# A change to a kernel

A Trainium2 kernel in raw Bass. Each change is traced through the code before it is run; then its result is given, and at the end why.

## The inputs

From the reference program:

~~~python
kernel_name = 'mk_prb_d2_jaxref_r4_c51c51'
~~~

The reference program's inputs, by name, type and shape:

~~~text
L0_attn_x: float32 [4, 2048, 256]
L0_attn_causal_mask: bool [1, 1, 512, 512]
L0_attn_W_qkv: float32 [256, 768]
L0_attn_W_out: float32 [256, 256]
L0_ffn_weight: float32 [256, 256]
L0_ffn_alpha: float32 [1]
L0_ffn_bias: float32 [256]
L1_attn_Wq: float32 [256, 256]
L1_attn_bq: float32 [256]
L1_attn_Wk: float32 [256, 64]
L1_attn_bk: float32 [64]
L1_attn_Wv: float32 [256, 64]
L1_attn_bv: float32 [64]
L1_attn_Wo: float32 [256, 256]
L1_attn_bo: float32 [256]
L1_ffn_gate_w: float32 [256, 8]
L1_ffn_Wu: float32 [8, 256, 64]
L1_ffn_Wv: float32 [8, 256, 64]
L1_ffn_Wo: float32 [8, 64, 256]
~~~

## The kernel

This version passes the check below. Parts that the changes do not touch are left out, as marked.

~~~python
from contextlib import ExitStack
import concourse.bass as bass
from concourse import mybir
F32 = mybir.dt.float32
BF16 = mybir.dt.bfloat16
U32 = mybir.dt.uint32
ALU = mybir.AluOpType
ACT = mybir.ActivationFunctionType
AX_X = mybir.AxisListType.X
P = 128
B, S, D = 4, 2048, 256
H, HD = 16, 16
KV = 4
G = H // KV
E, R = 8, 64
ER = E * R
C = D // P
TILES = S // P
W = 2
PAIRS = TILES // W
QB = 512
QT = S // QB
RB = QB // P
KC = S // P
UNITS = QT * KV * G
SUBS = KC * G
PARTS = 6
ROWS = PARTS * HD
MROW = ROWS
HB = 32
QKV1 = D + 2 * KV * HD
EPS_LN = 1e-5
EPS_DEN = 1e-6
LOADS = 17
CONSTS = 9
def two_layers(nc, x, W_qkv, W_out, W_tern, alpha, bias0, Wq, bq, Wk, bk, Wv, bv, Wo, bo, gate_w, Wu, Wve, Woe, out):
    ctx = ExitStack()
    with ctx:
        def sb(name, shape, dt=F32):
            return ctx.enter_context(nc.sbuf_tensor(name, shape, dt))
        def sem(name):
            return ctx.enter_context(nc.semaphore(name))
        bank = [ctx.enter_context(nc.psum_tensor(f"bank{i}", [P, 512], F32)) for i in range(8)]
        wqkv = sb("wqkv", [P, C, 3 * D])
        wout0 = sb("wout0", [P, C, D])
        tern_t = sb("tern_t", [P, C, D])
        w1 = sb("w1", [P, C, QKV1 + E])
        wu = sb("wu", [P, C, ER])
        wve = sb("wve", [P, C, ER])
        wout1 = sb("wout1", [P, C, D])
        woe = sb("woe", [P, ER // P, D])
        bias0_row = sb("bias0_row", [P, D])
        bo_row = sb("bo_row", [P, D])
        bias1_row = sb("bias1_row", [P, QKV1 + E])
        minus_half = sb("minus_half", [P, 1])
        minus_one = sb("minus_one", [P, RB])
        eps_ln = sb("eps_ln", [P, 1])
        carry = sb("carry", [P, 2 * W])
        carry_v = sb("carry_v", [P, 1])
        spare = sb("spare", [P, 13])
        eps_rows = sb("eps_rows", [P, 1])
        alpha_col = sb("alpha_col", [P, 1])
        ones = sb("ones", [P, P])
        tsum = sb("tsum", [P, 1])
        delta = sb("delta", [P, 2])
        ident = sb("ident", [P, P])
# ... lines 67 to 70 left out
        expert_no = sb("expert_no", [P, E])
# ... lines 72 to 75 left out
        def per_tile(name, shape, dt=F32):
            return [sb(f"{name}{j}", shape, dt) for j in range(W)]
        xin = per_tile("xin", [P, D])
        x1 = per_tile("x1", [P, D])
        st6 = per_tile("st6", [P, 6])
        mv = per_tile("mv", [P, 2])
        rstd = per_tile("rstd", [P, 1])
        xn = per_tile("xn", [P, D])
        xnT = per_tile("xnT", [P, C, P])
        phiqT = per_tile("phiqT", [P, C, P])
        phik = per_tile("phik", [P, C, P])
# ... lines 87 to 91 left out
        xn2T = per_tile("xn2T", [P, C, P])
        qkv = per_tile("qkv", [P, QKV1 + E])
        top8 = per_tile("top8", [P, 8])
        top8i = per_tile("top8i", [P, 8], U32)
        top8f = per_tile("top8f", [P, 8])
        gt = per_tile("gt", [P, 8])
        rden = per_tile("rden", [P, H])
        g1 = per_tile("g1", [P, E])
        g2 = per_tile("g2", [P, E])
        phikT = [xn[j][:].rearrange("p (c q) -> p c q", c=C) for j in range(W)]
# ... lines 102 to 108 left out
        NQK = D + KV * HD
# ... lines 110 to 131 left out
        s_x_in = [sem(f"s_x_in{j}") for j in range(W)]
        s_st_out = [sem(f"s_st_out{j}") for j in range(W)]
        def bk_(j, i):
            return bank[4 * j + i][:]
        S_BANK, MX_BANK, O_BANK, MISC_BANK = (0, 1), (2, 3, 4, 5), 6, 7
        AV_AFTER, MAXIMA_AFTER = 1, ((0,), (), (), (1, 2, 3))
        OUT_AT, TURN_AT, PROJ_AT, SHIFT_AT = 1, (3, 4), (7, 8, 9, 11), (2, 6, 10, 14)
        PROBS_RING, S_RING, MX_RING, UNIT_RING = 2, 2, 4, 2
        LEAD = G + 1
        BU = KV * G
        def unit_at(rel, qt):
            return (rel // G) % KV, rel % G, qt + rel // BU
        def tile_numbers(eng, b, p):
            return [eng.snap(b * TILES + p * W + (j + 1)) for j in range(W)]
# ... lines 146 to 186 left out
        def _(pool):
# ... lines 188 to 222 left out
            pool.wait_ge(s["w_all"], 16 * LOADS)
            with pool.Fori(0, B) as b:
                g.memset(state[0][:], 0.0).then_inc(s["state"], 1)
                with pool.Fori(0, PAIRS) as p:
                    n = tile_numbers(pool, b, p)
                    tile0 = pool.snap(p * W)
                    for j in range(W):
                        pool.wait_ge(s["mv"], n[j])
                        g.tensor_tensor(rstd[j][:], mv[j][:, 1:2], eps_ln[:], ALU.add).then_inc(s["veps"], 1)
                    for j in range(W):
                        pool.wait_ge(s["veps"], n[j])
                        g.tensor_tensor(rstd[j][:], rstd[j][:], minus_half[:], ALU.pow).then_inc(s["rstd"], 1)
                    for j in range(W):
                        pool.wait_ge(s["xn"], n[j])
                        g.tensor_tensor(x1[j][:], xin[j][:], bias0_row[:], ALU.add).then_inc(s["xb"], 1)
                    for half in range(C):
                        for j in range(W):
                            if half == 0:
                                pool.wait_ge(s["phiq"], n[j])
                            else:
                                pool.wait_ge(s["at_ps"], (n[0] - 1) * 4 + (2 * j + 2))
                            g.tensor_tensor(phiqx3[j], phiqT[j][:, half, :].unsqueeze(1).broadcast_to([P, 8, P]),
                                            head_rows[:].unsqueeze(2).broadcast_to([P, 8, P]), ALU.mult
# ... lines 246 to 250 left out
                    pool.wait_ge(s["ot_ps"], n[0])
                    g.tensor_tensor(state[0][:], state[1][:], osb[1][:], ALU.add).then_inc(s["state"], 1)
                    for j in range(W):
                        pool.wait_ge(s["mv2"], n[j])
                        g.tensor_tensor(rstd[j][:], mv[j][:, 1:2], eps_ln[:], ALU.add).then_inc(s["veps2"], 1)
                    for j in range(W):
                        pool.wait_ge(s["veps2"], n[j])
                        g.tensor_tensor(rstd[j][:], rstd[j][:], minus_half[:], ALU.pow).then_inc(s["rstd2"], 1)
                    for j in range(W):
                        pool.wait_ge(s["xn2"], n[j])
                        g.tensor_tensor(x1[j][:], x1[j][:], bo_row[:], ALU.add).then_inc(s["x1b"], 1)
                    for j in range(W):
# ... lines 263 to 279 left out
                        pool.wait_ge(s["gw"], n[j])
                        sv = su[j].rearrange("p (e r) -> p e r", e=E)
                        g.tensor_tensor(sv, sv, g1[j][:].unsqueeze(2).broadcast_to([P, E, R]), ALU.mult).then_inc(s["sg"], 1)
                def shift(unit, i):
                    u1 = pool.snap(unit + 1)
                    pool.wait_ge(s["mmax"], u1)
                    pool.wait_ge(s["mT_ps"], u1)
                    g.tensor_tensor(mtok[i][:, :, 0:1], mmax[i][:].unsqueeze(2), minus_one[:].unsqueeze(2), ALU.mult).then_inc(s["m1"], 1)
                    pool.wait_ge(s["m1"], u1)
                    g.tensor_tensor(mrest[:].unsqueeze(2), mmax[i][:].unsqueeze(2), mtok[i][:, :, 0:1], ALU.add
                                    ).then_inc(s["mrest"], 1)
                    pool.wait_ge(s["mrest"], u1)
                    g.tensor_tensor(mtok[i][:, :, 1:2], mrest[:].unsqueeze(2), minus_one[:].unsqueeze(2), ALU.mult).then_inc(s["m2"], 1)
                def block_pool(qt, last):
                    base = (b * QT + qt) * BU
                    for rel in range(LEAD, LEAD + BU):
                        if not (last and rel >= BU):
                            shift(base + rel, rel % 2)
# ... lines 298 to 303 left out
        def _(act):
# ... lines 305 to 307 left out
            act.wait_ge(s["const"], CONSTS)
            act.wait_ge(s["eps_rows"], 1)
            with act.Fori(0, B) as b:
                with act.Fori(0, PAIRS) as p:
                    n = tile_numbers(act, b, p)
                    for j in range(W):
                        act.wait_ge(s["xnT_ps"], n[j])
                        a.activation(xnT[j][:], bk_(j, 0)[:, 0:D].rearrange("p (c q) -> p c q", c=C), ACT.Copy
                                     ).then_inc(s["xnT"], 1)
                    for j in range(W):
                        act.wait_ge(s["q_ps"], n[j])
                        a.activation(phiqT[j][:], bk_(j, 1)[:, 0:D].rearrange("p (c q) -> p c q", c=C), ACT.Relu, scale=-1.0
                                     ).then_inc(s["negq"], 1)
# ... lines 321 to 326 left out
                        a.activation(phik[j][:], phik[j][:], ACT.Exp, scale=-1.0).then_inc(s["expk"], 1)
                        a.activation(vaug[j][:, :, 0:HD], bk_(j, 2)[:, D:2 * D].rearrange("p (h d) -> p h d", d=HD), ACT.Copy
                                     ).then_inc(s["vaug"], 1)
                    for j in range(W):
                        act.wait_ge(s["phikT_ps"], n[j])
                        a.activation(phikT[j], bk_(j, 0)[:, 0:D].rearrange("p (c q) -> p c q", c=C), ACT.Copy
                                     ).then_inc(s["phikT"], 1)
                    for j in range(W):
                        act.wait_ge(s["ot_ps"], n[j])
# ... lines 336 to 342 left out
                        act.wait_ge(s["xn2T_ps"], n[j])
                        a.activation(xn2T[j][:], bk_(j, 1)[:, 0:D].rearrange("p (c q) -> p c q", c=C), ACT.Copy
                                     ).then_inc(s["xn2T"], 1)
                    for j in range(W):
                        act.wait_ge(s["u_ps"], n[j])
                        a.activation(eu[j], bk_(j, 3), ACT.Tanh, scale=0.5).then_inc(s["tu"], 1)
                    for j in range(W):
# ... lines 350 to 356 left out
                    for j in range(W):
                        act.wait_ge(s["dv"], n[j])
                        a.activation(gt[j][:, 1:2], gt[j][:, 0:1], ACT.Exp).then_inc(s["edv"], 1)
                    for j in range(W):
                        act.wait_ge(s["sT_ps"], n[j])
                        a.activation(sT[j], bk_(j, 3).rearrange("p (c q) -> p c q", q=P), ACT.Copy).then_inc(s["sT"], 1)
                def shift_rows(unit, g, h, qt):
                    act.wait_ge(s["mT_ps"], unit + (1 + UNIT_RING))
                    a.activation(qaug[MROW:P, G * g + h, bass.ds(qt * QB, QB)],
                                 bank[MISC_BANK][MROW:P, 0:QB // 2].bitcast(BF16), ACT.Copy).then_inc(s["mT"], 1)
                def turn(blk, half):
                    act.wait_ge(s["turn_ps"], blk * 2 + (half + 1))
                    a.activation(on1T[:, 2 * half:2 * half + 2, :, :],
                                 bank[MISC_BANK][:].rearrange("p (r c q) -> p r c q", r=2, c=C), ACT.Copy).then_inc(s["turn"], 1)
# ... lines 371 to 402 left out
        def _(dve):
# ... lines 404 to 426 left out
            dve.wait_ge(s["const"], CONSTS)
            v.reduce_sum(eps_rows[:], eps_pick[:], AX_X).then_inc(s["eps_rows"], 1)
            v.memset(spare[:, 0:1], 0.0).then_inc(s["xb"], W)
            v.memset(spare[:, 1:2], 0.0).then_inc(s["probs"], S_RING)
            v.memset(spare[:, 2:3], 0.0).then_inc(s["av"], PROBS_RING)
            v.memset(spare[:, 3:4], 0.0).then_inc(s["mx"], MX_RING)
            v.memset(spare[:, 4:5], 0.0).then_inc(s["m2"], UNIT_RING)
# ... lines 434 to 438 left out
            for j in range(W):
                v.memset(spare[:, 6 + j:7 + j], 0.0).then_inc(s_st_out[j], 16)
            dve.wait_ge(s["w_all"], 16 * LOADS)
            def norm(j, n, src, k):
                sfx = "" if k == 1 else "2"
                return sfx
            with dve.Fori(0, B) as b:
                with dve.Fori(0, PAIRS) as p:
                    n = tile_numbers(dve, b, p)
                    pair = dve.snap(b * PAIRS + p + 1)
                    tok = [dve.snap(p * (W * P) + j * P) for j in range(W)]
                    def layer_norm(src, st, m, r, done, ready):
                        for j in range(W):
                            ready(j)
                            v.bn_stats(st6[j][:], src[j][:]).then_inc(s[st], 1)
                        dve.wait_ge(s[st], n[W - 1])
                        v.memset(carry_v[:], 0.0)
                        for j in range(W):
                            v.bn_aggr(mv[j][:], st6[j][:]).then_inc(s[m], 1)
                        for j in range(W):
                            dve.wait_ge(s[r], n[j])
                            v.tensor_scalar(xn[j][:], src[j][:], mv[j][:, 0:1], rstd[j][:], ALU.subtract, ALU.mult
                                            ).then_inc(s[done], 1)
                    for j in range(W):
                        dve.wait_ge(s_st_out[j], (b * (TILES // W) + 1) * 16)
                    layer_norm(xin, "st", "mv", "rstd", "xn", lambda j: dve.wait_ge(s_x_in[j], pair * 16))
                    for j in range(W):
                        dve.wait_ge(s["expq"], n[j])
                        v.scalar_tensor_tensor(out=phiqT[j][:].rearrange("p c q -> p (c q)"), in0=bk_(j, 1)[:, 0:D], scalar=1.0,
# ... lines 468 to 471 left out
                        v.scalar_tensor_tensor(out=phik[j][:].rearrange("p c q -> p (c q)"), in0=bk_(j, 2)[:, 0:D], scalar=1.0,
                                               in1=phik[j][:].rearrange("p c q -> p (c q)"), op0=ALU.add, op1=ALU.max
                                               ).then_inc(s["phik"], 1)
                    for j in range(W):
                        dve.wait_ge(s["u0_ps"], n[j])
                        v.tensor_tensor(osb[j][:].rearrange("p (c h e) -> p c h e", c=C, h=8),
                                        bk_(j, 3).rearrange("p (c h e) -> p c h e", c=C, h=8),
# ... lines 479 to 488 left out
                        dve.wait_ge(s["den_ps"], n[j])
                        o = bk_(j, 2).rearrange("p (h e) -> p h e", e=HB)
                        v.reciprocal(rden[j][:].unsqueeze(2), o[:, :, HD:HD + 1]).then_inc(s["rden"], 1)
                    for j in range(W):
                        dve.wait_ge(s["rden"], n[j])
                        v.tensor_tensor(on0[j], bk_(j, 2).rearrange("p (h e) -> p h e", e=HB)[:, :, 0:HD],
                                        rden[j][:].unsqueeze(2).broadcast_to([P, H, HD]), ALU.mult).then_inc(s["on"], 1)
                    for j in range(W):
                        dve.wait_ge(s["y0_ps"], n[j])
                        dve.wait_ge(s["xb"], n[j] + W)
                        v.tensor_tensor(x1[j][:], x1[j][:], bk_(j, 0)[:, 0:D], ALU.add).then_inc(s["x1"], 1)
                    layer_norm(x1, "st2", "mv2", "rstd2", "xn2", lambda j: dve.wait_ge(s["x1"], n[j]))
                    for j in range(W):
                        dve.wait_ge(s["prj_ps"], n[j])
                        v.tensor_tensor(qkv[j][:], bk_(j, 2)[:, 0:QKV1 + E], bias1_row[:], ALU.add).then_inc(s["qkv"], 1)
# ... lines 504 to 524 left out
                        v.tensor_copy(top8f[j][:], top8i[j][:]).then_inc(s["topf"], 1)
# ... lines 526 to 530 left out
                        dve.wait_ge(s["edv"], n[j])
                        v.tensor_scalar(gt[j][:, 2:3], gt[j][:, 1:2], 1.0, 2.0, ALU.add, ALU.mult).then_inc(s["gsum"], 1)
                    for j in range(W):
                        dve.wait_ge(s["ve_ps"], n[j])
                        dve.wait_ge(s["su"], n[j])
                        v.tensor_tensor(su[j], su[j], bk_(j, 0), ALU.mult).then_inc(s["sv"], 1)
                    for j in range(W):
                        dve.wait_ge(s["gsum"], n[j])
                        v.reciprocal(gt[j][:, 3:4], gt[j][:, 2:3]).then_inc(s["w1st"], 1)
                    for j in range(W):
                        dve.wait_ge(s["w1st"], n[j])
                        v.tensor_tensor(gt[j][:, 4:5], gt[j][:, 3:4], gt[j][:, 1:2], ALU.mult).then_inc(s["w2nd"], 1)
# ... lines 543 to 551 left out
                        dve.wait_ge(s["g1"], n[j])
                        dve.wait_ge(s["g2"], n[j])
                        v.tensor_tensor(g1[j][:], g1[j][:], g2[j][:], ALU.add).then_inc(s["gw"], 1)
                    for j in range(W):
                        dve.wait_ge(s["qa_ps"], n[j])
                        v.tensor_copy(qaug[0:ROWS, 0:8, bass.ds(tok[j], P)],
                                      bk_(j, 1).bitcast(BF16).rearrange("p (h q) -> p h q", h=8)[0:ROWS]).then_inc(s["qa"], 1)
# ... lines 559 to 568 left out
                        dve.wait_ge(s["x1b"], n[j])
                        v.tensor_tensor(xres[:, bass.ds(p * W + j, 1), :], x1[j][:].unsqueeze(1),
                                        bk_(j, 0)[:, 0:D].unsqueeze(1), ALU.add).then_inc(s["xres"], 1)
                def maxima(first, i, k):
                    dve.wait_ge(s["mx_ps"], first + (k + 1))
                    v.reduce_max(mx[i][:, k // 4, k % 4:k % 4 + 1], bank[MX_BANK[k % MX_RING]][:], AX_X).then_inc(s["mx"], 1)
                def unit_maximum(unit, first, i):
                    dve.wait_ge(s["mx"], first + (16 + MX_RING))
                    dve.wait_ge(s["m2"], unit + 1)
                    v.reduce_max(mmax[i][:], mx[i][:], AX_X).then_inc(s["mmax"], 1)
                def normalize(grp, g):
                    o = bank[MISC_BANK][:].rearrange("p (r h e) -> p r h e", r=RB, h=G)
                    dve.wait_ge(s["out_ps"], grp + 1)
                    v.reciprocal(rden1[:].unsqueeze(3), o[:, :, :, HD:HD + 1]).then_inc(s["rden1"], 1)
                    dve.wait_ge(s["rden1"], grp + 1)
                    v.tensor_tensor(on1.rearrange("p r (h g d) -> p r h g d", h=G, g=KV)[:, :, :, g, :], o[:, :, :, 0:HD],
                                    rden1[:].unsqueeze(3).broadcast_to([P, RB, G, HD]), ALU.mult).then_inc(s["on1"], 1)
                def projected(qt, r):
                    dve.wait_ge(s["y_ps"], b * TILES + qt * RB + (r + 1))
                    dve.wait_ge(s_st_out[r % W], (b * (TILES // W) + qt * (RB // W) + (r // W + 1)) * 16)
                    v.tensor_tensor(ytile[r % W][:].unsqueeze(1), xres[:, bass.ds(qt * RB + r, 1), :],
                                    bank[MISC_BANK][:, 0:D].unsqueeze(1), ALU.add).then_inc(s["y"], 1)
# ... lines 591 to 620 left out
        def _(pe):
# ... lines 622 to 633 left out
            pe.wait_ge(s["tern"], 1)
            pe.wait_ge(s["k_rows"], 2)
            with pe.Fori(0, B) as b:
                with pe.Fori(0, PAIRS) as p:
                    n = tile_numbers(pe, b, p)
                    for j in range(W):
                        pe.wait_ge(s["xn"], n[j])
                        for c in range(C):
                            last = t.transpose(bk_(j, 0)[:, c * P:(c + 1) * P], xn[j][:, c * P:(c + 1) * P], ident[:])
                        last.then_inc(s["xnT_ps"], 1)
                    for j in range(W):
                        pe.wait_ge(s["xnT"], n[j])
                        for m in range(C):
                            for c in range(C):
                                last = mm(bk_(j, 1)[:, m * P:(m + 1) * P], wqkv[:, c, m * P:(m + 1) * P], xnT[j][:, c, :],
                                          start=c == 0, stop=c == C - 1)
                        last.then_inc(s["q_ps"], 1)
                        for c in range(C):
                            last = mm(bk_(j, 2), xnT[j][:, c, :], wqkv[:, c, D:3 * D], start=c == 0, stop=c == C - 1)
                        last.then_inc(s["kv_ps"], 1)
                    for j in range(W):
                        pe.wait_ge(s["phik"], n[j])
                        for c in range(C):
                            last = t.transpose(bk_(j, 0)[:, c * P:(c + 1) * P], phik[j][:, c, :], ident[:])
                        last.then_inc(s["phikT_ps"], 1)
                        pe.wait_ge(s["vaug"], n[j])
                        for c in range(C):
# ... lines 661 to 663 left out
                    for half in range(C):
                        for j in range(W):
                            pe.wait_ge(s["phikT"], n[j])
                            pe.wait_ge(s["phiqx"], (n[j] - (j + 1)) * 2 + (half * W + j + 1))
                            for q in (2 * half, 2 * half + 1):
                                if q == 3:
                                    pe.wait_ge(s["um"], n[j])
                                mm(bk_(j, (1, 2, 0, 3)[q]), phikT[j][:, half, :],
                                   phiqx[j][:, (q % 2) * 512:(q % 2 + 1) * 512], start=True, stop=True).then_inc(s["at_ps"], 1)
# ... lines 673 to 685 left out
                        for g in range(KV):
                            last = t.transpose(bk_(j, 2)[:, g * P:(g + 1) * P], osb[j][:, g * P:(g + 1) * P], ident[:])
                        last.then_inc(s["den_ps"], 1)
                    for j in range(W):
                        pe.wait_ge(s["on"], n[j])
                        for c in range(C):
                            last = t.transpose(bk_(j, 1)[:, c * P:(c + 1) * P], am[j][:, c * P:(c + 1) * P], ident[:])
                        last.then_inc(s["onT_ps"], 1)
                    for j in range(W):
                        for c in range(C):
                            mm(bk_(j, 0)[:, 0:D], xnT[j][:, c, :], tern_t[:, c, :], start=c == 0, stop=False)
                        pe.wait_ge(s["onT"], n[j])
                        for c in range(C):
                            last = mm(bk_(j, 0)[:, 0:D], on0T[j][:, c, :], wout0[:, c, :], start=False, stop=c == C - 1)
# ... lines 700 to 707 left out
                        for c in range(C):
                            last = mm(bk_(j, 2)[:, 0:QKV1 + E], xn2T[j][:, c, :], w1[:, c, :], start=c == 0, stop=c == C - 1)
                        last.then_inc(s["prj_ps"], 1)
                    for j in range(W):
                        for w, dst, sm in ((wu, 3, "u_ps"), (wve, 0, "ve_ps")):
                            for c in range(C):
                                last = mm(bk_(j, dst), xn2T[j][:, c, :], w[:, c, :], start=c == 0, stop=c == C - 1)
                            last.then_inc(s[sm], 1)
                    def to_rows(j, bank_, tok, heads):
                        dst = bk_(j, bank_).bitcast(BF16)
                        for i, h in enumerate(heads):
                            last = t.transpose(dst[0:ROWS, i * P:(i + 1) * P], tok[j][:, h, 0:PARTS, :].rearrange("p s d -> p (s d)"),
                                               ident_b[:])
                        return last
                    for j in range(W):
                        pe.wait_ge(s["qtok_a"], n[j])
                        pe.wait_ge(s["qtok_p"], n[j] * 2)
                        to_rows(j, 1, qtok, range(0, 8)).then_inc(s["qa_ps"], 1)
                        pe.wait_ge(s["part0"], n[j])
                        to_rows(j, 2, qtok, range(8, 16)).then_inc(s["qb_ps"], 1)
                    for j in range(W):
# ... lines 729 to 738 left out
                        for c in range(ER // P):
                            last = mm(bk_(j, 0)[:, 0:D], sT[j][:, c, :], woe[:, c, :], start=c == 0, stop=c == ER // P - 1)
                        last.then_inc(s["y1_ps"], 1)
                def maxima(first, gg, h, qt, k):
                    pe.wait_ge(s["mx"], first + (k + 1))
                    mm(bank[MX_BANK[k % MX_RING]][:], qaug[0:ROWS, G * gg + h, bass.ds(qt * QB + (k // 4) * P, P)],
                       kaug[0:ROWS, gg, (k % 4) * 512:(k % 4 + 1) * 512], start=True, stop=True).then_inc(s["mx_ps"], 1)
                def shift_rows(unit, i):
                    pe.wait_ge(s["m2"], unit + (1 + UNIT_RING))
                    pe.wait_ge(s["mT"], unit + 1)
                    for r in range(RB):
                        last = t.transpose(bank[MISC_BANK][MROW:P, r * (P // 2):(r + 1) * (P // 2)].bitcast(BF16), mtok[i][:, r, :],
                                           ident_b[:])
                    last.then_inc(s["mT_ps"], 1)
                def to_queries(grp):
                    pe.wait_ge(s["osb1"], grp + 2)
                    pe.wait_ge(s["on1"], grp + 1)
                    for r in range(RB):
                        last = t.transpose(bank[MISC_BANK][:, r * P:(r + 1) * P], osb1[:, r * P:(r + 1) * P], ident[:])
                    last.then_inc(s["out_ps"], 1)
                def turn(blk, half, units):
                    pe.wait_ge(s["on1"], (blk + 1) * KV + 1)
                    if half == 0:
                        pe.wait_ge(s["mT"], units + 1)
                    else:
                        pe.wait_ge(s["turn"], blk * 2 + 1)
                    for r in range(2):
                        for c in range(C):
                            last = t.transpose(bank[MISC_BANK][:, (C * r + c) * P:(C * r + c + 1) * P],
                                               on1[:, 2 * half + r, c * P:(c + 1) * P], ident[:])
                    last.then_inc(s["turn_ps"], 1)
                def project(blk, r, units):
                    pe.wait_ge(s["turn"], blk * 2 + 2)
                    pe.wait_ge(s["y"], blk * RB + (r + 1))
                    pe.wait_ge(s["mT"], units + 1)
                    for c in range(C):
                        last = mm(bank[MISC_BANK][:, 0:D], on1T[:, r, c, :], wout1[:, c, :], start=c == 0, stop=c == C - 1)
                    last.then_inc(s["y_ps"], 1)
# ... lines 777 to 780 left out
                    def weighted(first, g, kc):
                        pe.wait_ge(s["probs"], first + (G * (kc + 1) + S_RING))
                        for h in range(G):
                            last = mm(bank[O_BANK][HB * h:HB * (h + 1), :], v1[:, kc, g, :], probs[(G * kc + h) % (2 * G)],
                                      start=kc == 0, stop=kc == KC - 1, skip_group_check=True)
                        last.then_inc(s["av"], 1)
# ... lines 787 to 842 left out
_INS = ["L0_attn_x", "L0_attn_W_qkv", "L0_attn_W_out", "L0_ffn_weight", "L0_ffn_alpha", "L0_ffn_bias",
        "L1_attn_Wq", "L1_attn_bq", "L1_attn_Wk", "L1_attn_bk", "L1_attn_Wv", "L1_attn_bv", "L1_attn_Wo", "L1_attn_bo",
        "L1_ffn_gate_w", "L1_ffn_Wu", "L1_ffn_Wv", "L1_ffn_Wo"]
def kernel(**inputs):
# ... lines 847 to 852 left out
    for name in _INS:
        a = _np.ascontiguousarray(inputs[name])
        arrays[f"in_{name}_dram"] = a
        args.append(nc.dram_tensor(f"in_{name}_dram", a.shape, _mybir.dt.from_np(a.dtype), kind="ExternalInput").ap())
    args.append(nc.dram_tensor("out_0_dram", (B, S, D), _mybir.dt.float32, kind="ExternalOutput").ap())
# ... lines 858 to 861 left out
~~~

## The check

Each version is built for the chip and then run in the instruction-level simulator with its race detector on. The run must end, and the outputs must be finite and agree with the reference within bounds. A version can fail by a data race, a semaphore race, a deadlock, NaN or inf, wrong values, a read of memory that it has not written, or a refusal by the build. The simulator fills memory that was never written with NaN and refuses most reads of bytes that still belong to an earlier tile. The race detector takes semaphore waits and drains, with what follows from them, as order. Queue order serves between TensorE's matmuls and transposes, except in the row-tile case below; on another engine it does not order a compute instruction's write after an earlier compute instruction's read, whatever the distance. It also counts as data races, when nothing orders them, two engines on one PSUM bank and 32-partition quadrant, reads included; two matmuls from different row tiles of one tiling mode into one bank and quadrant; and two Pool instructions in which different Q7 cores both read or both write the same 16 partitions, the cores being counted from each operand's start partition. A wait on an engine's compute instruction covers its earlier compute instructions. Most reads of SBUF or PSUM bytes last written under another tensor's name are refused, padding included.

## Change 1, to the kernel above

~~~diff
--- before.py
+++ after.py
@@ -57,7 +57,7 @@
         eps_ln = sb("eps_ln", [P, 1])
         carry = sb("carry", [P, 2 * W])
         carry_v = sb("carry_v", [P, 1])
-        spare = sb("spare", [P, 13])
+        spare = sb("spare", [P, 14])
         eps_rows = sb("eps_rows", [P, 1])
         alpha_col = sb("alpha_col", [P, 1])
         ones = sb("ones", [P, P])
@@ -223,22 +223,21 @@
             pool.wait_ge(s["w_all"], 16 * LOADS)
             with pool.Fori(0, B) as b:
                 g.memset(state[0][:], 0.0).then_inc(s["state"], 1)
-                with pool.Fori(0, PAIRS) as p:
+                def front_pool(n):
+                    for j in range(W):
+                        pool.wait_ge(s["mv"], n[j])
+                        g.tensor_tensor(rstd[j][:], mv[j][:, 1:2], eps_ln[:], ALU.add).then_inc(s["veps"], 1)
+                    for j in range(W):
+                        pool.wait_ge(s["veps"], n[j])
+                        g.tensor_tensor(rstd[j][:], rstd[j][:], minus_half[:], ALU.pow).then_inc(s["rstd"], 1)
+                def rest_pool(p, more):
                     n = tile_numbers(pool, b, p)
                     tile0 = pool.snap(p * W)
-                    for j in range(W):
-                        pool.wait_ge(s["mv"], n[j])
-                        g.tensor_tensor(rstd[j][:], mv[j][:, 1:2], eps_ln[:], ALU.add).then_inc(s["veps"], 1)
-                    for j in range(W):
-                        pool.wait_ge(s["veps"], n[j])
-                        g.tensor_tensor(rstd[j][:], rstd[j][:], minus_half[:], ALU.pow).then_inc(s["rstd"], 1)
-                    for j in range(W):
-                        pool.wait_ge(s["xn"], n[j])
-                        g.tensor_tensor(x1[j][:], xin[j][:], bias0_row[:], ALU.add).then_inc(s["xb"], 1)
                     for half in range(C):
                         for j in range(W):
                             if half == 0:
                                 pool.wait_ge(s["phiq"], n[j])
+                                pool.wait_ge(s["kt"], n[j])
                             else:
                                 pool.wait_ge(s["at_ps"], (n[0] - 1) * 4 + (2 * j + 2))
                             g.tensor_tensor(phiqx3[j], phiqT[j][:, half, :].unsqueeze(1).broadcast_to([P, 8, P]),
@@ -251,11 +250,14 @@
                     pool.wait_ge(s["ot_ps"], n[0])
                     g.tensor_tensor(state[0][:], state[1][:], osb[1][:], ALU.add).then_inc(s["state"], 1)
                     for j in range(W):
+                        g.tensor_tensor(x1[j][:], xin[j][:], bias0_row[:], ALU.add).then_inc(s["xb"], 1)
+                    for j in range(W):
                         pool.wait_ge(s["mv2"], n[j])
                         g.tensor_tensor(rstd[j][:], mv[j][:, 1:2], eps_ln[:], ALU.add).then_inc(s["veps2"], 1)
-                    for j in range(W):
                         pool.wait_ge(s["veps2"], n[j])
                         g.tensor_tensor(rstd[j][:], rstd[j][:], minus_half[:], ALU.pow).then_inc(s["rstd2"], 1)
+                    if more:
+                        front_pool(tile_numbers(pool, b, p + 1))
                     for j in range(W):
                         pool.wait_ge(s["xn2"], n[j])
                         g.tensor_tensor(x1[j][:], x1[j][:], bo_row[:], ALU.add).then_inc(s["x1b"], 1)
@@ -280,6 +282,10 @@
                         pool.wait_ge(s["gw"], n[j])
                         sv = su[j].rearrange("p (e r) -> p e r", e=E)
                         g.tensor_tensor(sv, sv, g1[j][:].unsqueeze(2).broadcast_to([P, E, R]), ALU.mult).then_inc(s["sg"], 1)
+                front_pool(tile_numbers(pool, b, 0))
+                with pool.Fori(0, PAIRS - 1) as p:
+                    rest_pool(p, True)
+                rest_pool(PAIRS - 1, False)
                 def shift(unit, i):
                     u1 = pool.snap(unit + 1)
                     pool.wait_ge(s["mmax"], u1)
@@ -308,12 +314,12 @@
             act.wait_ge(s["const"], CONSTS)
             act.wait_ge(s["eps_rows"], 1)
             with act.Fori(0, B) as b:
-                with act.Fori(0, PAIRS) as p:
-                    n = tile_numbers(act, b, p)
+                def copy_x(n):
                     for j in range(W):
                         act.wait_ge(s["xnT_ps"], n[j])
-                        a.activation(xnT[j][:], bk_(j, 0)[:, 0:D].rearrange("p (c q) -> p c q", c=C), ACT.Copy
+                        a.activation(xnT[j][:], bk_(j, 1)[:, 0:D].rearrange("p (c q) -> p c q", c=C), ACT.Copy
                                      ).then_inc(s["xnT"], 1)
+                def phi(n):
                     for j in range(W):
                         act.wait_ge(s["q_ps"], n[j])
                         a.activation(phiqT[j][:], bk_(j, 1)[:, 0:D].rearrange("p (c q) -> p c q", c=C), ACT.Relu, scale=-1.0
@@ -327,9 +333,11 @@
                         a.activation(phik[j][:], phik[j][:], ACT.Exp, scale=-1.0).then_inc(s["expk"], 1)
                         a.activation(vaug[j][:, :, 0:HD], bk_(j, 2)[:, D:2 * D].rearrange("p (h d) -> p h d", d=HD), ACT.Copy
                                      ).then_inc(s["vaug"], 1)
+                def rest_act(p, more):
+                    n = tile_numbers(act, b, p)
                     for j in range(W):
                         act.wait_ge(s["phikT_ps"], n[j])
-                        a.activation(phikT[j], bk_(j, 0)[:, 0:D].rearrange("p (c q) -> p c q", c=C), ACT.Copy
+                        a.activation(phikT[j], bk_(j, 1)[:, 0:D].rearrange("p (c q) -> p c q", c=C), ACT.Copy
                                      ).then_inc(s["phikT"], 1)
                     for j in range(W):
                         act.wait_ge(s["ot_ps"], n[j])
@@ -343,6 +351,9 @@
                         act.wait_ge(s["xn2T_ps"], n[j])
                         a.activation(xn2T[j][:], bk_(j, 1)[:, 0:D].rearrange("p (c q) -> p c q", c=C), ACT.Copy
                                      ).then_inc(s["xn2T"], 1)
+                    if more:
+                        following = tile_numbers(act, b, p + 1)
+                        copy_x(following)
                     for j in range(W):
                         act.wait_ge(s["u_ps"], n[j])
                         a.activation(eu[j], bk_(j, 3), ACT.Tanh, scale=0.5).then_inc(s["tu"], 1)
@@ -357,9 +368,17 @@
                     for j in range(W):
                         act.wait_ge(s["dv"], n[j])
                         a.activation(gt[j][:, 1:2], gt[j][:, 0:1], ACT.Exp).then_inc(s["edv"], 1)
+                    if more:
+                        phi(following)
                     for j in range(W):
                         act.wait_ge(s["sT_ps"], n[j])
                         a.activation(sT[j], bk_(j, 3).rearrange("p (c q) -> p c q", q=P), ACT.Copy).then_inc(s["sT"], 1)
+                n0 = tile_numbers(act, b, 0)
+                copy_x(n0)
+                phi(n0)
+                with act.Fori(0, PAIRS - 1) as p:
+                    rest_act(p, True)
+                rest_act(PAIRS - 1, False)
                 def shift_rows(unit, g, h, qt):
                     act.wait_ge(s["mT_ps"], unit + (1 + UNIT_RING))
                     a.activation(qaug[MROW:P, G * g + h, bass.ds(qt * QB, QB)],
@@ -427,6 +446,8 @@
             dve.wait_ge(s["const"], CONSTS)
             v.reduce_sum(eps_rows[:], eps_pick[:], AX_X).then_inc(s["eps_rows"], 1)
             v.memset(spare[:, 0:1], 0.0).then_inc(s["xb"], W)
+            v.memset(spare[:, 12:13], 0.0).then_inc(s["kt"], W)
+            v.memset(spare[:, 13:14], 0.0).then_inc(s["qb"], W)
             v.memset(spare[:, 1:2], 0.0).then_inc(s["probs"], S_RING)
             v.memset(spare[:, 2:3], 0.0).then_inc(s["av"], PROBS_RING)
             v.memset(spare[:, 3:4], 0.0).then_inc(s["mx"], MX_RING)
@@ -439,29 +460,18 @@
             for j in range(W):
                 v.memset(spare[:, 6 + j:7 + j], 0.0).then_inc(s_st_out[j], 16)
             dve.wait_ge(s["w_all"], 16 * LOADS)
-            def norm(j, n, src, k):
-                sfx = "" if k == 1 else "2"
-                return sfx
             with dve.Fori(0, B) as b:
-                with dve.Fori(0, PAIRS) as p:
-                    n = tile_numbers(dve, b, p)
-                    pair = dve.snap(b * PAIRS + p + 1)
-                    tok = [dve.snap(p * (W * P) + j * P) for j in range(W)]
-                    def layer_norm(src, st, m, r, done, ready):
-                        for j in range(W):
-                            ready(j)
-                            v.bn_stats(st6[j][:], src[j][:]).then_inc(s[st], 1)
-                        dve.wait_ge(s[st], n[W - 1])
-                        v.memset(carry_v[:], 0.0)
-                        for j in range(W):
-                            v.bn_aggr(mv[j][:], st6[j][:]).then_inc(s[m], 1)
-                        for j in range(W):
-                            dve.wait_ge(s[r], n[j])
-                            v.tensor_scalar(xn[j][:], src[j][:], mv[j][:, 0:1], rstd[j][:], ALU.subtract, ALU.mult
-                                            ).then_inc(s[done], 1)
-                    for j in range(W):
-                        dve.wait_ge(s_st_out[j], (b * (TILES // W) + 1) * 16)
-                    layer_norm(xin, "st", "mv", "rstd", "xn", lambda j: dve.wait_ge(s_x_in[j], pair * 16))
+                def statistics_x(j, n):
+                    dve.wait_ge(s_x_in[j], (n[0] + (W - 1)) * (16 // W))
+                    v.bn_stats(st6[j][:], xin[j][:]).then_inc(s["st"], 1)
+                    dve.wait_ge(s["st"], n[j])
+                    v.memset(carry_v[:], 0.0)
+                    v.bn_aggr(mv[j][:], st6[j][:]).then_inc(s["mv"], 1)
+                def normalized(src, ready, done, j, n):
+                    dve.wait_ge(s[ready], n[j])
+                    v.tensor_scalar(xn[j][:], src[j][:], mv[j][:, 0:1], rstd[j][:], ALU.subtract, ALU.mult
+                                    ).then_inc(s[done], 1)
+                def phi(n):
                     for j in range(W):
                         dve.wait_ge(s["expq"], n[j])
                         v.scalar_tensor_tensor(out=phiqT[j][:].rearrange("p c q -> p (c q)"), in0=bk_(j, 1)[:, 0:D], scalar=1.0,
@@ -472,6 +482,9 @@
                         v.scalar_tensor_tensor(out=phik[j][:].rearrange("p c q -> p (c q)"), in0=bk_(j, 2)[:, 0:D], scalar=1.0,
                                                in1=phik[j][:].rearrange("p c q -> p (c q)"), op0=ALU.add, op1=ALU.max
                                                ).then_inc(s["phik"], 1)
+                def rest_dve(p, more):
+                    n = tile_numbers(dve, b, p)
+                    tok = [dve.snap(p * (W * P) + j * P) for j in range(W)]
                     for j in range(W):
                         dve.wait_ge(s["u0_ps"], n[j])
                         v.tensor_tensor(osb[j][:].rearrange("p (c h e) -> p c h e", c=C, h=8),
@@ -489,7 +502,6 @@
                         dve.wait_ge(s["den_ps"], n[j])
                         o = bk_(j, 2).rearrange("p (h e) -> p h e", e=HB)
                         v.reciprocal(rden[j][:].unsqueeze(2), o[:, :, HD:HD + 1]).then_inc(s["rden"], 1)
-                    for j in range(W):
                         dve.wait_ge(s["rden"], n[j])
                         v.tensor_tensor(on0[j], bk_(j, 2).rearrange("p (h e) -> p h e", e=HB)[:, :, 0:HD],
                                         rden[j][:].unsqueeze(2).broadcast_to([P, H, HD]), ALU.mult).then_inc(s["on"], 1)
@@ -497,7 +509,19 @@
                         dve.wait_ge(s["y0_ps"], n[j])
                         dve.wait_ge(s["xb"], n[j] + W)
                         v.tensor_tensor(x1[j][:], x1[j][:], bk_(j, 0)[:, 0:D], ALU.add).then_inc(s["x1"], 1)
-                    layer_norm(x1, "st2", "mv2", "rstd2", "xn2", lambda j: dve.wait_ge(s["x1"], n[j]))
+                        dve.wait_ge(s["x1"], n[j])
+                        v.bn_stats(st6[j][:], x1[j][:]).then_inc(s["st2"], 1)
+                        dve.wait_ge(s["st2"], n[j])
+                        v.memset(carry_v[:], 0.0)
+                        v.bn_aggr(mv[j][:], st6[j][:]).then_inc(s["mv2"], 1)
+                        normalized(x1, "rstd2", "xn2", j, n)
+                    if more:
+                        following = tile_numbers(dve, b, p + 1)
+                        for j in range(W):
+                            statistics_x(j, following)
+                        for j in range(W):
+                            dve.wait_ge(s["xn2T_ps"], n[j])
+                            normalized(xin, "rstd", "xn", j, following)
                     for j in range(W):
                         dve.wait_ge(s["prj_ps"], n[j])
                         v.tensor_tensor(qkv[j][:], bk_(j, 2)[:, 0:QKV1 + E], bias1_row[:], ALU.add).then_inc(s["qkv"], 1)
@@ -531,27 +555,29 @@
                         dve.wait_ge(s["edv"], n[j])
                         v.tensor_scalar(gt[j][:, 2:3], gt[j][:, 1:2], 1.0, 2.0, ALU.add, ALU.mult).then_inc(s["gsum"], 1)
                     for j in range(W):
+                        dve.wait_ge(s["gsum"], n[j])
+                        v.reciprocal(gt[j][:, 3:4], gt[j][:, 2:3]).then_inc(s["w1st"], 1)
+                    for j in range(W):
+                        dve.wait_ge(s["w1st"], n[j])
+                        v.tensor_tensor(gt[j][:, 4:5], gt[j][:, 3:4], gt[j][:, 1:2], ALU.mult).then_inc(s["w2nd"], 1)
+                    for j in range(W):
+                        dve.wait_ge(s["topf"], n[j])
+                        v.tensor_scalar(g1[j][:], expert_no[:], top8f[j][:, 0:1], gt[j][:, 3:4], ALU.is_equal, ALU.mult
+                                        ).then_inc(s["g1"], 1)
+                    for j in range(W):
+                        dve.wait_ge(s["w2nd"], n[j])
+                        v.tensor_scalar(g2[j][:], expert_no[:], top8f[j][:, 1:2], gt[j][:, 4:5], ALU.is_equal, ALU.mult
+                                        ).then_inc(s["g2"], 1)
+                    for j in range(W):
+                        dve.wait_ge(s["g1"], n[j])
+                        dve.wait_ge(s["g2"], n[j])
+                        v.tensor_tensor(g1[j][:], g1[j][:], g2[j][:], ALU.add).then_inc(s["gw"], 1)
+                    if more:
+                        phi(following)
+                    for j in range(W):
                         dve.wait_ge(s["ve_ps"], n[j])
                         dve.wait_ge(s["su"], n[j])
                         v.tensor_tensor(su[j], su[j], bk_(j, 0), ALU.mult).then_inc(s["sv"], 1)
-                    for j in range(W):
-                        dve.wait_ge(s["gsum"], n[j])
-                        v.reciprocal(gt[j][:, 3:4], gt[j][:, 2:3]).then_inc(s["w1st"], 1)
-                    for j in range(W):
-                        dve.wait_ge(s["w1st"], n[j])
-                        v.tensor_tensor(gt[j][:, 4:5], gt[j][:, 3:4], gt[j][:, 1:2], ALU.mult).then_inc(s["w2nd"], 1)
-                    for j in range(W):
-                        dve.wait_ge(s["topf"], n[j])
-                        v.tensor_scalar(g1[j][:], expert_no[:], top8f[j][:, 0:1], gt[j][:, 3:4], ALU.is_equal, ALU.mult
-                                        ).then_inc(s["g1"], 1)
-                    for j in range(W):
-                        dve.wait_ge(s["w2nd"], n[j])
-                        v.tensor_scalar(g2[j][:], expert_no[:], top8f[j][:, 1:2], gt[j][:, 4:5], ALU.is_equal, ALU.mult
-                                        ).then_inc(s["g2"], 1)
-                    for j in range(W):
-                        dve.wait_ge(s["g1"], n[j])
-                        dve.wait_ge(s["g2"], n[j])
-                        v.tensor_tensor(g1[j][:], g1[j][:], g2[j][:], ALU.add).then_inc(s["gw"], 1)
                     for j in range(W):
                         dve.wait_ge(s["qa_ps"], n[j])
                         v.tensor_copy(qaug[0:ROWS, 0:8, bass.ds(tok[j], P)],
@@ -569,6 +595,16 @@
                         dve.wait_ge(s["x1b"], n[j])
                         v.tensor_tensor(xres[:, bass.ds(p * W + j, 1), :], x1[j][:].unsqueeze(1),
                                         bk_(j, 0)[:, 0:D].unsqueeze(1), ALU.add).then_inc(s["xres"], 1)
+                n0 = tile_numbers(dve, b, 0)
+                for j in range(W):
+                    dve.wait_ge(s_st_out[j], (b * (TILES // W) + 1) * 16)
+                    statistics_x(j, n0)
+                for j in range(W):
+                    normalized(xin, "rstd", "xn", j, n0)
+                phi(n0)
+                with dve.Fori(0, PAIRS - 1) as p:
+                    rest_dve(p, True)
+                rest_dve(PAIRS - 1, False)
                 def maxima(first, i, k):
                     dve.wait_ge(s["mx_ps"], first + (k + 1))
                     v.reduce_max(mx[i][:, k // 4, k % 4:k % 4 + 1], bank[MX_BANK[k % MX_RING]][:], AX_X).then_inc(s["mx"], 1)
@@ -634,13 +670,13 @@
             pe.wait_ge(s["tern"], 1)
             pe.wait_ge(s["k_rows"], 2)
             with pe.Fori(0, B) as b:
-                with pe.Fori(0, PAIRS) as p:
-                    n = tile_numbers(pe, b, p)
+                def turn_x(n):
                     for j in range(W):
                         pe.wait_ge(s["xn"], n[j])
                         for c in range(C):
-                            last = t.transpose(bk_(j, 0)[:, c * P:(c + 1) * P], xn[j][:, c * P:(c + 1) * P], ident[:])
+                            last = t.transpose(bk_(j, 1)[:, c * P:(c + 1) * P], xn[j][:, c * P:(c + 1) * P], ident[:])
                         last.then_inc(s["xnT_ps"], 1)
+                def project_x(n, before):
                     for j in range(W):
                         pe.wait_ge(s["xnT"], n[j])
                         for m in range(C):
@@ -648,13 +684,18 @@
                                 last = mm(bk_(j, 1)[:, m * P:(m + 1) * P], wqkv[:, c, m * P:(m + 1) * P], xnT[j][:, c, :],
                                           start=c == 0, stop=c == C - 1)
                         last.then_inc(s["q_ps"], 1)
+                        if before is not None:
+                            pe.wait_ge(s["qkv"], before[j])
                         for c in range(C):
                             last = mm(bk_(j, 2), xnT[j][:, c, :], wqkv[:, c, D:3 * D], start=c == 0, stop=c == C - 1)
                         last.then_inc(s["kv_ps"], 1)
+                def rest_pe(p, more):
+                    n = tile_numbers(pe, b, p)
                     for j in range(W):
                         pe.wait_ge(s["phik"], n[j])
-                        for c in range(C):
-                            last = t.transpose(bk_(j, 0)[:, c * P:(c + 1) * P], phik[j][:, c, :], ident[:])
+                        pe.wait_ge(s["kt"], n[j])
+                        for c in range(C):
+                            last = t.transpose(bk_(j, 1)[:, c * P:(c + 1) * P], phik[j][:, c, :], ident[:])
                         last.then_inc(s["phikT_ps"], 1)
                         pe.wait_ge(s["vaug"], n[j])
                         for c in range(C):
@@ -666,7 +707,9 @@
                             pe.wait_ge(s["phikT"], n[j])
                             pe.wait_ge(s["phiqx"], (n[j] - (j + 1)) * 2 + (half * W + j + 1))
                             for q in (2 * half, 2 * half + 1):
-                                if q == 3:
+                                if q == 1:
+                                    pe.wait_ge(s["qb"], n[j])
+                                if q == 2:
                                     pe.wait_ge(s["um"], n[j])
                                 mm(bk_(j, (1, 2, 0, 3)[q]), phikT[j][:, half, :],
                                    phiqx[j][:, (q % 2) * 512:(q % 2 + 1) * 512], start=True, stop=True).then_inc(s["at_ps"], 1)
@@ -686,14 +729,14 @@
                         for g in range(KV):
                             last = t.transpose(bk_(j, 2)[:, g * P:(g + 1) * P], osb[j][:, g * P:(g + 1) * P], ident[:])
                         last.then_inc(s["den_ps"], 1)
+                        for c in range(C):
+                            mm(bk_(j, 0)[:, 0:D], xnT[j][:, c, :], tern_t[:, c, :], start=c == 0, stop=False)
                     for j in range(W):
                         pe.wait_ge(s["on"], n[j])
                         for c in range(C):
                             last = t.transpose(bk_(j, 1)[:, c * P:(c + 1) * P], am[j][:, c * P:(c + 1) * P], ident[:])
                         last.then_inc(s["onT_ps"], 1)
                     for j in range(W):
-                        for c in range(C):
-                            mm(bk_(j, 0)[:, 0:D], xnT[j][:, c, :], tern_t[:, c, :], start=c == 0, stop=False)
                         pe.wait_ge(s["onT"], n[j])
                         for c in range(C):
                             last = mm(bk_(j, 0)[:, 0:D], on0T[j][:, c, :], wout0[:, c, :], start=False, stop=c == C - 1)
@@ -708,11 +751,19 @@
                         for c in range(C):
                             last = mm(bk_(j, 2)[:, 0:QKV1 + E], xn2T[j][:, c, :], w1[:, c, :], start=c == 0, stop=c == C - 1)
                         last.then_inc(s["prj_ps"], 1)
-                    for j in range(W):
-                        for w, dst, sm in ((wu, 3, "u_ps"), (wve, 0, "ve_ps")):
-                            for c in range(C):
-                                last = mm(bk_(j, dst), xn2T[j][:, c, :], w[:, c, :], start=c == 0, stop=c == C - 1)
-                            last.then_inc(s[sm], 1)
+                    if more:
+                        following = tile_numbers(pe, b, p + 1)
+                        turn_x(following)
+                    for j in range(W):
+                        for c in range(C):
+                            last = mm(bk_(j, 3), xn2T[j][:, c, :], wu[:, c, :], start=c == 0, stop=c == C - 1)
+                        last.then_inc(s["u_ps"], 1)
+                    if more:
+                        project_x(following, n)
+                    for j in range(W):
+                        for c in range(C):
+                            last = mm(bk_(j, 0), xn2T[j][:, c, :], wve[:, c, :], start=c == 0, stop=c == C - 1)
+                        last.then_inc(s["ve_ps"], 1)
                     def to_rows(j, bank_, tok, heads):
                         dst = bk_(j, bank_).bitcast(BF16)
                         for i, h in enumerate(heads):
@@ -722,6 +773,9 @@
                     for j in range(W):
                         pe.wait_ge(s["qtok_a"], n[j])
                         pe.wait_ge(s["qtok_p"], n[j] * 2)
+                        if more:
+                            pe.wait_ge(s["phiq"], following[j])
+                            pe.wait_ge(s["phik"], following[j])
                         to_rows(j, 1, qtok, range(0, 8)).then_inc(s["qa_ps"], 1)
                         pe.wait_ge(s["part0"], n[j])
                         to_rows(j, 2, qtok, range(8, 16)).then_inc(s["qb_ps"], 1)
@@ -739,6 +793,12 @@
                         for c in range(ER // P):
                             last = mm(bk_(j, 0)[:, 0:D], sT[j][:, c, :], woe[:, c, :], start=c == 0, stop=c == ER // P - 1)
                         last.then_inc(s["y1_ps"], 1)
+                n0 = tile_numbers(pe, b, 0)
+                turn_x(n0)
+                project_x(n0, None)
+                with pe.Fori(0, PAIRS - 1) as p:
+                    rest_pe(p, True)
+                rest_pe(PAIRS - 1, False)
                 def maxima(first, gg, h, qt, k):
                     pe.wait_ge(s["mx"], first + (k + 1))
                     mm(bank[MX_BANK[k % MX_RING]][:], qaug[0:ROWS, G * gg + h, bass.ds(qt * QB + (k // 4) * P, P)],
~~~

### Trace

1. The hunks, in order.
- `spare` grows to 14 columns.
- Pool: loop split into `front_pool` and `rest_pool`; the x1 = xin + bias0 op moves behind `ot_ps` and loses its `xn` wait; a `kt` wait is added; veps2/rstd2 share one loop.
- ACT: `copy_x` and `phi` run a pair ahead; the xn and phik transposes are read from bank 1.
- DVE: `kt` and `qb` are primed with W=2; `statistics_x`, `normalized`, `phi` run ahead; the gate chain moves before `sv`.
- PE: `turn_x` and `project_x` run ahead; `kt`, `qb` and earlier `um` waits are added; the tern matmuls move up; `to_rows` waits for `phiq`/`phik` of the next pair.

2. Counts. For b=0, p=0, `n`=[1,2]; p=1 gives [3,4]; p=7 gives [15,16]. `statistics_x` waits for (n[0]+1)*8 = 16, 32, ..., 128, equal to the old `pair * 16`; b=1, p=0 gives 18*8=144, also equal. The loop runs p=0..6 with `more`, then p=7 without, so each front is issued exactly 8 times per batch.

3. Does `kt >= n[j]` mean the right tile? With 2 primed, p=1, j=0 needs 3, which is one real increment: tile 0 of pair 0. `qb` works alike. The increments are in left-out DVE lines. Those ten lines fit the qb and kt copies plus the y1 loop head. Whether a left-out wait uses the old count cannot be read.

4. Pool's x1 write without `xn`. Could it overtake DVE's `xres` read of pair p-1, or the xin load? `ot_ps` n[0] follows PE's `um` waits for both tiles. DVE issues `um` of pair p after `xres` of p-1, and xn of p earlier still. Both x1 and xin are therefore ordered. `xb` still follows every read of the old xin, as the loader needs. DVE's own x1 add keeps `xb >= n[j] + W`.

5. Statistics buffers. bn_stats of the next pair rewrites `st6` after bn_aggr of mv2 read it; `rstd2` passed through Pool's `mv2` wait, which closes that. bn_aggr then rewrites `mv`, which `normalized(x1, ...)` read just before on the same engine. `dve.wait_ge(s["st"], n[j])` waits on a later DVE instruction and covers that read. Pool's rewrite of `rstd` waits for the next `mv`, later than DVE's read of rstd2.

6. xn. `normalized(xin, ...)` overwrites what PE transposes; `dve.wait_ge(s["xn2T_ps"], n[j])` precedes it. The alias phikT is written only after `phikT_ps`, later on PE than `turn_x`.

7. Bank 1, pair p to p+1. xn2T is read by ACT. The projection of both tiles reads the copied xn2T, so its wait (left out) precedes `turn_x`. `xnT` precedes q; `phiq` of the next pair precedes `to_rows(j, 1, ...)`, and phiq follows ACT's Relu read through `expq`. Next, `kt` precedes the phik transposes, and `phikT` precedes quarter q=0.

8. Bank 2. kv waits for `qkv`, DVE's last read of the projection. `to_rows(j, 2, ...)` waits for `phik`, but ACT also reads this bank for `vaug`, issued after `expk`. Is that read ordered? In the version before, DVE's phik read and ACT's vaug read share the bank, which the check counts as a conflict, so a left-out wait before phik must order them, that is, cover vaug. The `phik` wait then carries it. Quarter q=1 waits for `qb`.

9. Banks 0 and 3. Quarter q=2 writes bank 0, where `xres` of p-1 was read; `um` at q==2 follows it and still precedes q=3. For bank 3, ACT's sT copy is now issued after the next vaug, so `vaug` no longer covers it. But PE's y1 matmuls read sT before the next `rest_pe`, so that order comes from their own wait. The tern matmuls open bank 0 before `on`; the attention tiles were consumed before the transposes of `osb`. The transposes between go to banks 1 and 2, so the first-matmul clear, which the Trainium skill's PSUM page limits to one bank and the written quadrants, does not disturb the open group.

10. Inputs of the early front. xnT is last read by the tern matmuls, before `turn_x` on PE. phiqT and phik of pair p are consumed before `q_ps` and `kv_ps` of p+1. Pool's phiqx write waits for `kt`, so token tiles sharing those bytes have been transposed. The aliases in lines 102 to 108 are left out.

11. Deadlock? DVE tile 0 waits for `rstd2` n[0], and the merged Pool loop gives it before asking for mv2 n[1]. Pool then waits for the next `mv`, which needs xin, freed by `xb`. PE's `turn_x` needs xn; `project_x` needs ACT's `copy_x` and DVE's qkv, neither of which needs ve. ACT's `phi` follows edv; DVE's gate chain precedes its own `phi`. `ve_ps` comes before `to_rows`. No cycle appears.

12. Gate reorder. g1 reads gt[:, 3:4]; the w2nd loop waited for `w1st`, so it is ready. Formerly `gw` followed `sv` on DVE, and Pool's `wait_ge(s["gw"])` covered the su product. Now `gw` precedes `sv`. Is there a Pool wait on `sv`? The line before the printed `gw` wait is left out. If absent, Pool and DVE race on su. The printed lines do not settle this, and `sv` has its own semaphore.

13. Names and build. `rest_pool` uses `g` as the engine without rebinding it; `rest_pe` rebinds `g` only locally. With p=7, `pool.snap(p * W)` and `dve.snap(...)` get plain integers; `bass.ds` takes these too. The extra snaps live across the body and raise register use. Column 13 fits the 14 columns. `norm` had no printed caller.

14. Batch change. `turn_x(n0)` now writes banks 1 and 5 after attention; PE has waited for `probs` before its last weighted sums, and xn follows DVE's maxima. DVE's front now waits for `s_st_out` once per batch, at the value formerly repeated.

15. Forecast: a pass. The riskiest printed access is the bf16 transpose into bank 2 over the next pair's kv, closed by `pe.wait_ge(s["phik"], following[j])`. The main remaining risk is a data race on su, with a left-out wait using an old count next.

Verdict before the run: it passes the check (chance of passing: 70 in 100).

### Result

The version passed the check.

## Why change 1 passed

A near version read memory that it had not written, or went out of bounds:

~~~text
RuntimeError: Attempt to read data for psum tensor bank4 (id: 5) accessed memory that's uninitialized
~~~

From that version to this one:

~~~diff
--- before.py
+++ after.py
@@ -318,5 +318,5 @@
                     for j in range(W):
                         act.wait_ge(s["xnT_ps"], n[j])
-                        a.activation(xnT[j][:], bk_(j, 0)[:, 0:D].rearrange("p (c q) -> p c q", c=C), ACT.Copy
+                        a.activation(xnT[j][:], bk_(j, 1)[:, 0:D].rearrange("p (c q) -> p c q", c=C), ACT.Copy
                                      ).then_inc(s["xnT"], 1)
                 def phi(n):
@@ -338,5 +338,5 @@
                     for j in range(W):
                         act.wait_ge(s["phikT_ps"], n[j])
-                        a.activation(phikT[j], bk_(j, 0)[:, 0:D].rearrange("p (c q) -> p c q", c=C), ACT.Copy
+                        a.activation(phikT[j], bk_(j, 1)[:, 0:D].rearrange("p (c q) -> p c q", c=C), ACT.Copy
                                      ).then_inc(s["phikT"], 1)
                     for j in range(W):
~~~

The move changes one half of two producer and consumer pairs in each of two engines. `turn_x` now transposes xn into `bk_(j, 1)`, and `copy_x` must read `bk_(j, 1)`. The phik transposes also go there, and the `phikT` copy must follow. The waits on `xnT_ps` and `phikT_ps` give order only, and they hold whichever bank ACT reads.

The near version keeps both ACT reads on `bk_(j, 0)` while PE fills bank 1. For j=1 that operand is bank 4, the tensor in the message. At `copy_x(n0)` of the first batch, no printed PE write has reached bank 4. The failing read is therefore likely the first `copy_x` for j=1. The message does not name the instruction. That bank 0 did not fail first suggests earlier setup writes to it, in lines left out.

With both reads on bank 1, each copy reads what the awaited transposes wrote. Reuse is then kept by ordering: `xnT` before the q matmuls, `phiq` and `kt` before the phik transposes, and `phikT` before quarter q=0, which writes bank 1.

The deciding rule is the check's: never-written PSUM may as a rule not be read. Message and code agree on it.

The trace in hindsight. The forecast was right. Step 7 decided most of it: it follows bank 1 from xn2T through xnT, q, phik and quarter q=0. Step 1 notes that ACT reads bank 1, but no step sets the bank of each transpose beside that of its copy, the point on which the near version failed. Steps 3, 4, 7, 8, 9 and 12 lean on left-out lines, among them the `kt`, `qb` and `um` increments, the wait before the projection of xn2T, the wait before `phik`, the wait before the y1 matmuls, the xin loader, and a Pool wait on `sv`. The pass shows no reported race on su and no old count that fails in the simulator; the form of those lines stays unseen. Step 11's finding of no cycle and step 13's doubt about the build are settled for this check. No chip run is shown.

To carry over. When a change moves a transpose to another PSUM bank, compare the bank index in each producer with that in the engine that copies it out, since a correct semaphore wait does not show that the two name the same bank.
